# Feed-forward tail of the post-layernorm kernel: kept hidden tiles for the last down products, order of the last norm, and the test that picks the feed-forward variant

A Trainium2 kernel in raw Bass, reviewed for correctness before it was run.

## The reference

~~~python
import numpy as np
import jax
import jax.numpy as jnp
def _softmax(x, axis=-1):
    return jax.nn.softmax(x, axis=axis)
def _gelu(x):
    return jax.nn.gelu(x, approximate=True)
def _silu(x):
    return jax.nn.silu(x)
def _sigmoid(x):
    return jax.nn.sigmoid(x)
def _layernorm(x, axis=-1, eps=1e-05):
    m = jnp.mean(x, axis=axis, keepdims=True)
    v = jnp.var(x, axis=axis, keepdims=True)
    return (x - m) / jnp.sqrt(v + eps)
def _scatter_add(tgt, idx, src, axis=0):
    return tgt.at[idx].add(src)
def _segment_sum(src, seg, n):
    return jax.ops.segment_sum(src, seg, n)
kernel_name = 'mk_seq_postln_d1_jaxref_r4_859797'
def setup_inputs(seed: int=0):
    np.random.seed(seed)
    _w = jnp.asarray
    def _L0_attn_setup():
        import jax, jax.numpy as jnp
        import numpy as np
        B, T, D = (2, 512, 512)
        HQ, HKV = (32, 8)
        HD = D // HQ
        G = HQ // HKV
        ROPE_BASE = 10000.0
        def _rope(q, k):
            t, d = (q.shape[2], q.shape[3])
            inv_freq = 1.0 / ROPE_BASE ** (jnp.arange(0, d, 2, dtype=jnp.float32) / d)
            ang = jnp.arange(t, dtype=jnp.float32)[:, None] * inv_freq[None, :]
            cos = jnp.concatenate([jnp.cos(ang), jnp.cos(ang)], axis=-1)[None, None]
            sin = jnp.concatenate([jnp.sin(ang), jnp.sin(ang)], axis=-1)[None, None]
            def rot_half(x):
                x1, x2 = jnp.split(x, 2, axis=-1)
                return jnp.concatenate([-x2, x1], axis=-1)
            return (q * cos + rot_half(q) * sin, k * cos + rot_half(k) * sin)
        key = jax.random.key(seed)
        ks = jax.random.split(key, 5)
        s = 0.02
        x = jax.random.normal(ks[0], (B, T, D), dtype=jnp.float32)
        Wq = jax.random.normal(ks[1], (D, D), dtype=jnp.float32) * s
        Wk = jax.random.normal(ks[2], (HKV * HD, D), dtype=jnp.float32) * s
        Wv = jax.random.normal(ks[3], (HKV * HD, D), dtype=jnp.float32) * s
        Wo = jax.random.normal(ks[4], (D, D), dtype=jnp.float32) * s
        return {'x': x, 'Wq': Wq, 'bq': jnp.zeros((D,), jnp.float32), 'Wk': Wk, 'bk': jnp.zeros((HKV * HD,), jnp.float32), 'Wv': Wv, 'bv': jnp.zeros((HKV * HD,), jnp.float32), 'Wo': Wo, 'bo': jnp.zeros((D,), jnp.float32)}
    _L0_attn_in = _L0_attn_setup()
    def _L0_ffn_setup():
        import jax, jax.numpy as jnp
        import numpy as np
        HIDDEN = 512
        INTER = 1408
        B, S = (2, 512)
        def _ternary(key, shape):
            return jax.random.randint(key, shape, -1, 2).astype(jnp.float32)
        key = jax.random.key(seed)
        ks = jax.random.split(key, 7)
        x = jax.random.normal(ks[0], (B, S, HIDDEN), dtype=jnp.float32)
        gate_w = _ternary(ks[1], (INTER, HIDDEN))
        up_w = _ternary(ks[2], (INTER, HIDDEN))
        down_w = _ternary(ks[3], (HIDDEN, INTER))
        gate_s = jax.random.uniform(ks[4], (INTER,), minval=0.01, maxval=0.1, dtype=jnp.float32)
        up_s = jax.random.uniform(ks[5], (INTER,), minval=0.01, maxval=0.1, dtype=jnp.float32)
        down_s = jax.random.uniform(ks[6], (HIDDEN,), minval=0.01, maxval=0.1, dtype=jnp.float32)
        return {'x': x, 'gate_w': gate_w, 'up_w': up_w, 'down_w': down_w, 'gate_s': gate_s, 'up_s': up_s, 'down_s': down_s}
    _L0_ffn_in = _L0_ffn_setup()
    _d = {'L0_attn_x': _L0_attn_in['x'], 'L0_attn_Wq': _L0_attn_in['Wq'], 'L0_attn_bq': _L0_attn_in['bq'], 'L0_attn_Wk': _L0_attn_in['Wk'], 'L0_attn_bk': _L0_attn_in['bk'], 'L0_attn_Wv': _L0_attn_in['Wv'], 'L0_attn_bv': _L0_attn_in['bv'], 'L0_attn_Wo': _L0_attn_in['Wo'], 'L0_attn_bo': _L0_attn_in['bo'], 'L0_ffn_gate_w': _L0_ffn_in['gate_w'], 'L0_ffn_up_w': _L0_ffn_in['up_w'], 'L0_ffn_down_w': _L0_ffn_in['down_w'], 'L0_ffn_gate_s': _L0_ffn_in['gate_s'], 'L0_ffn_up_s': _L0_ffn_in['up_s'], 'L0_ffn_down_s': _L0_ffn_in['down_s']}
    _x0 = _d['L0_attn_x']
    _d['L0_attn_x'] = jax.random.normal(jax.random.fold_in(jax.random.key(seed), 1), (2, 1024, 512), dtype=_x0.dtype)
    del _x0
    return _d
def reference(L0_attn_x, L0_attn_Wq, L0_attn_bq, L0_attn_Wk, L0_attn_bk, L0_attn_Wv, L0_attn_bv, L0_attn_Wo, L0_attn_bo, L0_ffn_gate_w, L0_ffn_up_w, L0_ffn_down_w, L0_ffn_gate_s, L0_ffn_up_s, L0_ffn_down_s):
    def _L0_attn_ref(x, Wq, bq, Wk, bk, Wv, bv, Wo, bo):
        import jax, jax.numpy as jnp
        import numpy as np
        B, T, D = (2, 512, 512)
        HQ, HKV = (32, 8)
        HD = D // HQ
        G = HQ // HKV
        ROPE_BASE = 10000.0
        def _rope(q, k):
            t, d = (q.shape[2], q.shape[3])
            inv_freq = 1.0 / ROPE_BASE ** (jnp.arange(0, d, 2, dtype=jnp.float32) / d)
            ang = jnp.arange(t, dtype=jnp.float32)[:, None] * inv_freq[None, :]
            cos = jnp.concatenate([jnp.cos(ang), jnp.cos(ang)], axis=-1)[None, None]
            sin = jnp.concatenate([jnp.sin(ang), jnp.sin(ang)], axis=-1)[None, None]
            def rot_half(x):
                x1, x2 = jnp.split(x, 2, axis=-1)
                return jnp.concatenate([-x2, x1], axis=-1)
            return (q * cos + rot_half(q) * sin, k * cos + rot_half(k) * sin)
        b, t, _ = x.shape
        Q = (x @ Wq.T + bq).reshape(b, t, HQ, HD).transpose(0, 2, 1, 3)
        K = (x @ Wk.T + bk).reshape(b, t, HKV, HD).transpose(0, 2, 1, 3)
        V = (x @ Wv.T + bv).reshape(b, t, HKV, HD).transpose(0, 2, 1, 3)
        Q, K = _rope(Q, K)
        K = jnp.repeat(K, G, axis=1)
        V = jnp.repeat(V, G, axis=1)
        scores = jnp.einsum('bhqd,bhkd->bhqk', Q, K) / np.sqrt(HD).astype(np.float32)
        w = jax.nn.softmax(scores, axis=-1)
        attn = jnp.einsum('bhqk,bhkd->bhqd', w, V)
        out = attn.transpose(0, 2, 1, 3).reshape(b, t, D)
        return out @ Wo.T + bo
    def _L0_ffn_ref(x, gate_w, up_w, down_w, gate_s, up_s, down_s):
        import jax, jax.numpy as jnp
        import numpy as np
        HIDDEN = 512
        INTER = 1408
        B, S = (2, 512)
        def _ternary(key, shape):
            return jax.random.randint(key, shape, -1, 2).astype(jnp.float32)
        b, s, h = x.shape
        xf = x.reshape(b * s, h)
        g = jnp.einsum('th,ih->ti', xf, gate_w) * gate_s
        u = jnp.einsum('th,ih->ti', xf, up_w) * up_s
        hdn = jax.nn.silu(g) * u
        out = jnp.einsum('ti,hi->th', hdn, down_w) * down_s
        return out.reshape(b, s, -1)
    x = L0_attn_x
    x = _layernorm(x + _L0_attn_ref(x, L0_attn_Wq, L0_attn_bq, L0_attn_Wk, L0_attn_bk, L0_attn_Wv, L0_attn_bv, L0_attn_Wo, L0_attn_bo), axis=-1)
    x = _layernorm(x + _L0_ffn_ref(x, L0_ffn_gate_w, L0_ffn_up_w, L0_ffn_down_w, L0_ffn_gate_s, L0_ffn_up_s, L0_ffn_down_s), axis=-1)
    return x
_drawn_inputs = setup_inputs
def setup_inputs(seed=0):
    import zlib
    import numpy as np
    out = dict(_drawn_inputs(seed))
    spreads = {'L0_attn_bq': (0.0, 0.8),
     'L0_attn_bk': (0.0, 0.8),
     'L0_attn_bv': (0.0, 0.1),
     'L0_attn_bo': (0.0, 0.1)}
    factors = {'L0_attn_Wq': 8.0, 'L0_attn_Wk': 8.0, 'L0_attn_Wv': 6.824}
    for name, (base, spread) in spreads.items():
        noise = np.random.default_rng([zlib.crc32(name.encode()), seed]).standard_normal(out[name].shape)
        drawn = base * np.exp(spread * noise) if base else spread * noise
        out[name] = jnp.asarray(drawn.astype(out[name].dtype))
    for name, factor in factors.items():
        out[name] = (out[name] * factor).astype(out[name].dtype)
    return out
~~~

## The kernel before

This version passed the check below.

Parts that the change does not touch are left out, as marked.

~~~python
from contextlib import ExitStack
import numpy as np
import concourse.bass as bass
import concourse.mybir as mybir
F32 = mybir.dt.float32
F32R = mybir.dt.float32r
BF16 = mybir.dt.bfloat16
ALU = mybir.AluOpType
ACT = mybir.ActivationFunctionType
AX = mybir.AxisListType
B, T, D = 2, 1024, 512
NKV, HD, F = 8, 16, 1408
KT = D // 128
FI = F // 128
NG = B * NKV
LEAD = 4
NP_ = 8
QPART = (0, 1, 0)
KPART = (0, 0, 1)
NC_ = 16 * len(KPART)
class Count:
    def __init__(self, sem):
# ... lines 23 to 28 left out
class Queue:
# ... lines 30 to 37 left out
    def do(self, fn, c=None, n=1):
# ... lines 39 to 42 left out
        return c.add(n)
    def run(self, e, flag):
        for f in self.items:
            f(e)
# ... lines 47 to 53 left out
def post_ln_layer(nc, xT_d, x_d, wqk_d, wv_d, bqk_d, bv_d, wo_d, bo_d, wf_d, gs_d, us_d, ds_d,
                  cos_d, sin_d, id_d, sw_d, sel_d, out_d):
    mscr = nc.dram_tensor("mscr", [2, 2, 4, 512], F32, kind="Internal").ap()
    pscr = nc.dram_tensor("pscr", [2 * 5, 2, 128, 1024], F32, kind="Internal").ap()
    vscr = nc.dram_tensor("vscr", [8, 256, 1024], F32, kind="Internal").ap()
    rscr = nc.dram_tensor("rscr", [8, 8, 1024], F32, kind="Internal").ap()
    with ExitStack() as ctx:
        def sb(name, shape, dt=F32):
            return ctx.enter_context(nc.sbuf_tensor(name, shape, dt))
        counts = []
        def count(name):
            counts.append(Count(ctx.enter_context(nc.semaphore(name))))
# ... lines 66 to 89 left out
        A = sb("A", [128, 17152])
# ... lines 91 to 102 left out
        NB_ = 9216 + 512 * NP_ + 2208 + 1024 + 6144 + 1024
        base = nc.sbuf_base
        Bn = sb("Bn", [128, NB_])
        def at(name, off, shape, dt=F32):
            return nc.alloc_sbuf_tensor_at(name, shape, dt, offset=base + off)
        sel = at("sel", base_a - base + 4 * 14720, [128, 6, 128], F32R)
# ... lines 109 to 135 left out
        AT = [Bn[:, o + 1024 * i:o + 1024 * i + 1024] for i in range(6)]
        o += 6144
        RB = Bn[:, o:o + 1024]
        o += 1024
        assert o == NB_
        PSA = ctx.enter_context(nc.psum_tensor("PSA", [128, 4, 512], F32))
        PS2 = ctx.enter_context(nc.psum_tensor("PS2", [128, 3, 512], F32))
        PV = ctx.enter_context(nc.psum_tensor("PV", [128, 512], F32))
# ... lines 144 to 192 left out
        def slot():
            s = 1 - ring[0]
            ring[0] = s
            pe.wait(c_rel[s].now())
            return s, PSA[:, 2 * s:2 * s + 2, :]
        c_ev = count("c_ev")
# ... lines 199 to 208 left out
        last_xT = {}
        def product(ps, b, m, h, k, c):
            if b == 0:
                pe.wait(r_wqk[m], r_xT[b][h])
# ... lines 213 to 246 left out
        def project(b, m, banks=None):
# ... lines 248 to 282 left out
            write_parts(b, m, i, qrots[i], qraw[i])
        def evacuate_raw(m, raw, h, ps, r, i, banks):
            act.wait(r, r_bqk, *free_raw[i])
            r = act.do(lambda e: e.activation(raw[:, 512 * h:512 * h + 512], ps, ACT.Identity, bias=bqk[:, m:m + 1]), c_ev)
# ... lines 287 to 450 left out
        def scores(n, qh, kt, g):
# ... lines 452 to 461 left out
            if c >= NP_:
                act.wait(r_pv[(c - NP_) // 4])
            r_exp[c] = act.do(lambda e: e.activation(Pb[c % NP_], PS2[:, c % 3, :], ACT.Exp, scale=0.25), c_exp)
            free2[c % 3] = (r_exp[c],)
        def weigh(u):
            n, w = divmod(u, 16)
            qh, kt = divmod(w, 8)
            b, kv = divmod(n, NKV)
            if kt == 0:
                pe.wait(r_vp[b], *(free2[3] if u == 0 else ()))
# ... lines 472 to 484 left out
        def finish(n, qh, r):
            b, kv = divmod(n, NKV)
            h = 2 * n + qh
            kc = b * 4 + kv // 2
# ... lines 489 to 492 left out
            sp.wait(r_pve[h])
            rows = slice(128 * (kv % 2), 128 * (kv % 2) + 128)
            v = sp.do(lambda e: e.dma_start(vscr[kc, rows, 512 * qh:512 * qh + 512], pvs[h % 2]), c_num[h % 2], 16)
            r_num[h] = (v,)
            if kv % 2 == 1 and qh == 1:
                if kc < 7:
                    regroup(kc)
        def regroup(kc):
# ... lines 501 to 506 left out
            if kc >= 6:
                sp.wait(r_pj[0])
            elif kc >= 4:
                sp.wait(last_xT[1])
            r_nr[kc] = sp.do(lambda e: e.dma_start(AT[kc % 6], src[:, 0:16, :]), c_nr[kc % 2], 16)
# ... lines 512 to 516 left out
        def reciprocals(between=lambda: None):
            while dve_later:
# ... lines 519 to 530 left out
                r = sp.do(lambda e: e.dma_start(
                    RB, rscr[kc].rearrange("(h o) t -> h o t", o=1).to_broadcast([8, 16, 1024])), c_rb, 16)
                at = AT[kc % 6]
                pool.wait(r, r_nr[kc])
                r_at[kc] = pool.do(lambda e: e.tensor_tensor(at, at, RB, ALU.mult), c_at)
        c_y = count("c_y")
        c_st = count("c_st")
# ... lines 538 to 560 left out
        def out_project(b, t2, parts=None):
# ... lines 562 to 566 left out
            else:
                s, ps = slot()
                halves = [ps[:, j, :] for j in range(2)]
            rows = [x1[b][:, 2 * t2 + j, :] for j in range(2)]
            for j in range(2):
                t = 2 * t2 + j
# ... lines 573 to 575 left out
                for k in range(KT):
                    kc = 4 * b + k
                    if parts:
                        (xh_, xl_), (wh_, wl_), waits = parts[k]
                        pe.wait(*waits)
                        pairs = [(x[:, c], w) for x, w in ((xh_, wh_), (xl_, wh_), (xh_, wl_))]
                    else:
                        pe.wait(r_at[kc])
                        pairs = [(AT[kc % 6][:, c], wo[:, k, :])]
                    for i, (x, w) in enumerate(pairs):
                        end = k == KT - 1 and i == len(pairs) - 1
                        r = pe.do(lambda e, j=j, x=x, w=w, first=(k == 0 and i == 0), end=end: e.matmul(
                            halves[j], x, w, start=first, stop=end), c_fill if end else None)
                dve.wait(r, r_xb[b])
                y = dve.do(lambda e, j=j: e.tensor_tensor(rows[j], rows[j], halves[j], ALU.add),
                           c_y if b == 0 or j == 0 else c_rel[s])
                if b == 0:
                    free2[banks[j]] = (y,)
            r_pj[b] = r
            r_y[b, t2] = y
            if b == 0:
# ... lines 597 to 599 left out
        def first_norm(b, t2):
            rows = [x1[b][:, 2 * t2 + j, :] for j in range(2)]
            yield from normalise(rows, rows, [r_y[b, t2]], c_x1, lambda r: r_x1.__setitem__((b, t2), r))
        r_as, r_wos = {}, {}
        def split_at(k):
# ... lines 605 to 616 left out
        def reload_wo():
            sp.wait(r_pj[0])
            r_late["wo"] = load(wo[:, :, :], wo_d, "l_wo2")
        def whole(*gens):
            for g in gens:
                for _ in g:
                    pass
        def spread(gen, n, w, gaps):
            blocks.setdefault((n, w), []).append(gen)
            u = 16 * n + w
            for gap in gaps:
                u += gap
                background.setdefault(divmod(u, 16), []).append(lambda: next(gen, None))
        blocks, before = {}, {}
        cur = [0]
# ... lines 632 to 640 left out
        def fill(i, h, *ks):
            m = (4, 0)[i]
            for k in ks:
                r = product(banks[i][:, h, :], 0, m, h, k, c_fill if k == KT - 1 else None)
            return r
        def evacuate(i, h, r):
            act.wait(r, r_bqk)
            raw = cols_of(i, h)[0]
            return act.do(lambda e: e.activation(raw, banks[i][:, h, :], ACT.Identity,
                                                 bias=bqk[:, (4, 0)[i]:(4, 0)[i] + 1]), c_ev)
        def place_k(h, r):
            v = []
            for p, q in ((0, act), (64, dve)):
                v.append(place(q, Kt[0][p:p + NC_, 512 * h:512 * h + 512], banks[0][p:p + NC_, h, :], r))
            return v
        r = fill(0, 0, 0, 1, 2, 3)
        e_k0 = evacuate(0, 0, r)
# ... lines 658 to 719 left out
        def steps():
            for k, (n, qt, g) in enumerate(stream):
                yield from maxima(n, g, qt)
                if k % 16 == 15:
# ... lines 724 to 726 left out
        def advance(k):
            for _ in range(k):
                next(halves, None)
        half1 = second_half()
        vals = values(0, (0, 1))
        advance(4)
        next(half1)
        next(vals)
        for k in range(7):
            advance(4)
            if k == 2:
                next(half1)
            if k == 4:
                next(half1)
                second = project(0, 1, (2, 3))
            if k < 4:
                next(vals)
                next(vals, None)
            else:
                next(second)
                next(second)
        third = project(0, 2, (0, 3))
        fine = [second, second, *[third] * 8]
        for k in range(LEAD):
            advance(4)
            for _ in range(3 if k < 2 else 2):
                next(fine.pop(0))
            if k == 0:
                next(second)
                gather(1)
        for w, g in ((1, second), (2, second), (3, second), (4, third), (7, third), (9, third), (10, third)):
            put(0, w, lambda g=g: next(g, None))
        put(0, 0, lambda: load_late("wo", "bo", "ds", "gs", "us"))
        for part in range(4):
# ... lines 761 to 787 left out
        def load_ffn(i):
            sp.wait(last_xT[1])
            if i >= 2:
                sp.wait(r_pj[0])
            if i >= 4:
                sp.wait(r_parts[1, 2], r_parts[1, 3], r_xb[1])
# ... lines 794 to 796 left out
        U16 = mybir.dt.uint16
        lowsum, lowf = at("lowsum", 80512, [128, 512])[:, :], at("lowf", 78464, [128, 512])[:, :]
        r_low = []
        def add_low(i):
            low = wf[:, i].rearrange("p j c -> p (j c)").bitcast(U16).rearrange("p (j c two) -> p j c two", j=3, two=2)
            pool.wait(r_w[i], r_pv[cur[0] - 1])
            if i == 0:
                pool.wait(r_pj[0])
            for j in range(3):
                pool.wait(*r_low[-1:])
                dst = lowsum if (i, j) == (0, 0) else lowf
                r_low.append(pool.do(lambda e, j=j, dst=dst: e.tensor_copy(dst, low[:, j, :, 0]), c_low))
                if dst is lowf:
                    pool.wait(r_low[-1])
                    r_low.append(pool.do(lambda e: e.tensor_tensor(lowsum, lowsum, lowf, ALU.add), c_low))
        def low_bits():
            dve.wait(r_low[-1])
            r = dve.do(lambda e: e.tensor_reduce(lowb[:, :], lowsum, AX.X, ALU.max), c_flag)
            r_low.append(r)
            yield
            s, ps = slot()
            pe.wait(r, r_cst)
            r = pe.do(lambda e: e.matmul(ps[0:1, 0, 0:1], lowb[:, :], ones[:, :], start=True, stop=True), c_fill)
            dve.wait(r)
            r = dve.do(lambda e: e.tensor_scalar(flag[0:1, 0:1], ps[0:1, 0, 0:1], 0.0, None, ALU.is_gt), c_rel[s])
            yield
            for q in (sp, pe, act, dve, pool):
                q.wait(r)
            yield
        parts0 = {}
        outs = [out_project(0, t2, parts0) for t2 in range(4)]
        for t2 in range(4):
            spread(outs[t2], 10 + t2 // 2, 3 + 8 * (t2 % 2), ())
        for t2, (n, w) in enumerate(((10, 11), (11, 3), (11, 11))):
            before[n, w] = lambda t2=t2: whole(outs[t2])
        for n in range(NG):
            if n + 2 < NG:
                put(n, {0: 13, 6: 5}.get(n, 3), lambda n=n: gather(n + 2))
        for i in range(FI):
            w = 11 * 16 + 5 + 8 * (i // 2) + 3 * (i % 2)
            put(w // 16, w % 16, lambda i=i: load_ffn(i))
            w = 11 * 16 + 4 + 8 * (1, 1, 2, 3, 3, 4, 4, 5, 5, 6, 7)[i]
            put(w // 16, w % 16, lambda i=i: add_low(i))
        look = low_bits()
        for n, w in ((15, 0), (15, 1), (15, 2)):
            put(n, w, lambda: next(look))
        U = 16 * NG
        SPLIT = U - 13
        def unit(u, fill=None):
            if u < U:
                n, w = divmod(u, 16)
                qh, kt = divmod(w, 8)
                for g in range(4):
                    if fill and g == 3:
                        for _ in range(2):
                            next(fill)
                    scores(n, qh, kt, g)
                    advance(1)
                if fill:
                    for _ in range(2):
                        next(fill)
                cur[0] = u
                if (n, w) in before:
                    before[n, w]()
            if u >= 1:
                if u == U and fill:
                    for _ in range(4):
                        next(fill)
                weigh(u - 1)
            if u < U:
                for gen in blocks.get((n, w), []):
                    next(gen)
                if w == {2: 11, 4: 11, 12: 6, 14: 6}.get(n, 3):
                    reciprocals()
# ... lines 871 to 876 left out
        c_sg = count("c_sg")
        c_hh = count("c_hh")
        c_hl = count("c_hl")
        c_dn = count("c_dn")
        c_z = count("c_z")
        c_za = count("c_za")
        c_gu = count("c_gu")
        c_sa = count("c_sa")
        c_sd = count("c_sd")
        c_o = count("c_o")
        c_out = [count(f"c_out{i}") for i in range(2)]
        c_wr = [[count(f"c_wr{i}_{p}") for p in range(2)] for i in range(FI)]
        def bank(t):
            return PS2[:, t, :] if t < 3 else PV[:, :]
        sg = [at("sg0", 8192, [128, 512])[:, :], at("sg1", 28672, [128, 512])[:, :]]
        hTx = [[at(f"hT{p}{i}", 2048 * (2 * i + j), [128, 512], F32R) for j, p in enumerate("hl")] for i in range(2)]
        x1Tx = [[at(f"x1T{p}{n}", o + 8192 * j, [128, KT, 512], F32R) for j, p in enumerate("hl")]
                for n, o in enumerate((12288, 32 * ((base_a + 8223) // 32) - base))]
        wplace = ([32768, 34816, 10240] + [53248, 55296, 30720] + [74368, 76416, 78464] + [80512, 94848]
                  + [36864 + 2048 * j for j in range(8)] + [57344 + 2048 * j for j in range(4)]
                  + [in_a(7680 + 512 * j) for j in range(10)])
        wr = [[at(f"wr{i}_{j}", wplace[3 * i + j], [128, 512], F32R) for j in range(3)] for i in range(FI)]
        ath1 = [at(f"ath1{k}", in_a(12800 + 1024 * k), [128, 1024], F32R) for k in range(KT)]
        atl1 = [at(f"atl1{k}", 66176 + 4096 * ((4 + k) % 6), [128, 1024], F32R) for k in range(KT)]
        woh1 = [at(f"woh1{k}", p, [128, 512], F32R)
                for k, p in enumerate((in_a(6160), in_a(6672), 90752, 92800))]
        x1Tf = [at("x1Tf0", 10240, [128, KT, 512]), at("x1Tf1", 36864, [128, KT, 512])]
        hTf = [at(f"hTf{i}", 30720 + 2048 * i, [128, 512])[:, :] for i in range(3)]
        def copy_weights(i, part, *waits):
            sp.wait(r_w[i], *waits)
            for j in ((0, 1), (2,))[part]:
                r_wr[i, part] = sp.do(lambda e, j=j: e.dma_start(wr[i][j][:, :].bitcast(F32), wf[:, i, j]),
                                      c_wr[i][part], 16)
        r_wr = {}
        free_b = []
        def feed_forward(exact):
            r_xt, r_h, r_dn, r_zf, r_gu = {}, {}, {}, {}, {}
            r_zd = [(), ()]
            r_bank = {}
            if exact:
                zz = [A[:, 512 * t:512 * t + 512] for t in range(4)]
            else:
                zzt = at("zzf", 30720 + 14336, [128, 4, 512])
                zz = [zzt[:, t, :] for t in range(4)]
            def turn_x1(tb, pair):
                b = tb // 2
                t2 = 2 * (tb % 2) + pair
                s, ps = slot()
                pe.wait(r_x1[b, t2], r_id)
                for j in range(2):
                    for k in range(KT):
                        r = pe.do(lambda e, j=j, k=k: e.transpose(ps[:, j, 128 * k:128 * k + 128],
                                                                  x1[b][:, 2 * t2 + j, 128 * k:128 * k + 128],
                                                                  ident[:, :]),
                                  c_fill if (j, k) == (1, KT - 1) else None)
                r_fill = r
                if tb > 0 or not exact:
                    act.wait(r, r_s2last[NG - 2])
                if exact:
                    dve.wait(r_s2last[NG - 2])
                if exact and tb >= 1:
                    waits = [r_wr[i, p] for i in range(1, 5) for p in range(2)] if tb == 1 else [r_gu[tb - 2]]
                    act.wait(*waits)
                    dve.wait(*waits)
                if not exact:
                    act.wait(*free_b)
                    if tb >= 2:
                        act.wait(r_gu[tb - 2])
                for j in range(2):
                    c0 = 256 * pair + 128 * j
                    src = ps[:, j, :].rearrange("p (k c) -> p k c", k=KT)
                    if exact:
                        hi, lo = (x[:, :, c0:c0 + 128] for x in x1Tx[tb % 2])
                        if tb == 0:
                            dve.wait(r_fill)
                            r = dve.do(lambda e, hi=hi, src=src: e.tensor_copy(hi, src), c_xl)
                        else:
                            r = act.do(lambda e, hi=hi, src=src: e.copy(hi, src), c_xt)
                        dve.wait(r, r_fill)
                        r = dve.do(lambda e, hi=hi, lo=lo, src=src: e.tensor_tensor(
                            lo, src, hi.bitcast(F32), ALU.subtract), c_xl if j == 0 else c_rel[s])
                    else:
                        r = act.do(lambda e, c0=c0, src=src: e.copy(x1Tf[tb % 2][:, :, c0:c0 + 128], src),
                                   c_xt if j == 0 else c_rel[s])
                r_xt[tb] = r_xt.get(tb, []) + [r]
            def gate_up(tb, i):
                early = exact and (tb, i) == (0, 2)
                if early:
                    ps, c_free = PS2[:, 1:3, :], c_z
                else:
                    s, ps = slot()
                    c_free = c_rel[s]
                pe.wait(*r_xt[tb])
                if exact:
                    pe.wait(r_wr[i, 0])
                for j in range(2):
                    if early:
                        pe.wait(r_exp[4 * U - 3 + j])
                    for k in range(KT):
                        if exact:
                            pairs = [(wr[i][j][:, 128 * k:128 * k + 128], x[:, k, :]) for x in x1Tx[tb % 2]]
                        else:
                            pairs = [(wf[:, i, j, 128 * k:128 * k + 128], x1Tf[tb % 2][:, k, :])]
                        for m, (w, x) in enumerate(pairs):
                            end = k == KT - 1 and m == len(pairs) - 1
                            r = pe.do(lambda e, j=j, k=k, m=m, w=w, x=x, end=end: e.matmul(
                                ps[:, j, :], w, x, start=(k == 0 and m == 0), stop=end),
                                (c_gu if early else c_fill) if j == 1 and end else None)
                            if (j, k, m) != (1, KT - 1, len(pairs) - 1):
                                yield
                r_gu[tb] = r
                yield
                q = tb * FI + i
                act.wait(r, r_late["gs"], r_s2last[NG - 1])
                if q >= 2:
                    act.wait(r_h[q - 2])
                r = act.do(lambda e: e.activation(sg[q % 2], ps[:, 0, :], ACT.Silu, scale=gs[:, i:i + 1]), c_sg)
                dve.wait(r, r_late["us"])
                dve.wait(*(() if exact else free_b))
                if exact:
                    hf, (hi, lo) = sg[q % 2], hTx[q % 2]
                else:
                    hf = hTf[q % 3]
                    if q >= 3:
                        dve.wait(r_dn[q - 3])
                r = dve.do(lambda e: e.scalar_tensor_tensor(out=hf, in0=ps[:, 1, :], scalar=us[:, i:i + 1],
                                                            in1=sg[q % 2], op0=ALU.mult, op1=ALU.mult), c_free)
                r_bank[q] = r
                yield
                r_h[q] = r
                if exact:
                    if q >= 2:
                        act.wait(r_dn[q - 2])
                        dve.wait(r_dn[q - 2])
                    act.wait(r)
                    r = act.do(lambda e: e.copy(hi[:, :], hf), c_hh)
                    dve.wait(r)
                    r = dve.do(lambda e: e.tensor_tensor(lo[:, :], hf, hi[:, :].bitcast(F32), ALU.subtract), c_hl)
                    r_h[q] = r
            def down_tile(tb, i, t, done):
                q = tb * FI + i
                pe.wait(r_h[q])
                if exact:
                    pe.wait(r_wr[i, 1])
                    pairs = [(h[:, 128 * t:128 * t + 128], wr[i][2][:, :]) for h in hTx[q % 2]]
                else:
                    pairs = [(hTf[q % 3][:, 128 * t:128 * t + 128], wf[:, i, 2, :])]
                for m, (h, w) in enumerate(pairs):
                    last = m == len(pairs) - 1
                    r = pe.do(lambda e, m=m, h=h, w=w, last=last: e.matmul(
                        bank(t), h, w, start=(i == 0 and m == 0), stop=(i == FI - 1 and last)),
                        done if last else None)
                return r
            def down(tb, i):
                q = tb * FI + i
                if i == 0:
                    pe.wait(*([r_exp[4 * U - 1], r_pve[2 * NG - 1]] if tb == 0 else r_zf[tb - 1]))
                    if exact and tb == 0:
                        pe.wait(r_bank[2])
                for t in range(4):
                    r = down_tile(tb, i, t, c_dn if t == 3 else None)
                r_dn[q] = r
            def second_norm(tb):
                b = tb // 2
                r_zf[tb] = []
                dve.wait(r_dn[tb * FI + FI - 1], r_late["ds"])
                if exact:
                    dve.wait(*(r_wr[i, p] for i in range(2) for p in range(2)))
                for t in range(4):
                    dve.wait(*r_zd[t // 2])
                    r = dve.do(lambda e, t=t: e.tensor_tensor(zz[t], bank(t), ds[:, :], ALU.mult), c_z)
                    r_zf[tb].append(r)
                yield
                for t in range(4):
                    dve.wait(r_zf[tb][t])
                    r = dve.do(lambda e, t=t: e.tensor_tensor(zz[t], zz[t], x1[b][:, 4 * (tb % 2) + t, :], ALU.add),
                               c_z)
                got = []
                yield from normalise(zz, zz, [r], c_o, got.append)
                sp.wait(got[0])
                for t in range(4):
                    t0 = 512 * tb + 128 * t
                    v = sp.do(lambda e, t=t, t0=t0: e.dma_start(out_d[t0:t0 + 128, :], zz[t]), c_out[t // 2], 16)
                    r_zd[t // 2] = (v,)
            def last_norm():
                got = {}
                for t, i in ((0, 9), (1, 9), (2, 9), (0, 10), (1, 10), (3, 9), (2, 10), (3, 10)):
                    got[t] = down_tile(3, i, t, c_dn)
                r_dn[3 * FI + FI - 1] = got[3]
                dve.wait(r_late["ds"], *last_ln)
                r_add, r_pow = {}, {}
                def scale(t):
                    dve.wait(got[t], *r_zd[t // 2])
                    r = dve.do(lambda e: e.tensor_tensor(zz[t], bank(t), ds[:, :], ALU.mult), c_z)
                    q, c = (dve, c_z) if t == 3 else (pool, c_za)
                    q.wait(r)
                    r_add[t] = q.do(lambda e: e.tensor_tensor(zz[t], zz[t], x1[1][:, 4 + t, :], ALU.add), c)
                def measure(t):
                    dve.wait(r_add[t])
                    r = dve.do(lambda e: e.bn_stats(st[:, t, :], zz[t]), c_st)
                    dve.wait(r)
                    r = dve.do(lambda e: e.bn_aggr(mv[:, t, :], st[:, t, :]), c_st)
                    pool.wait(r)
                    r = pool.do(lambda e: e.tensor_scalar(ve[:, 0, t:t + 1], mv[:, t, 1:2], 1e-5, None, ALU.add), c_ve)
                    pool.wait(r)
                    r_pow[t] = pool.do(lambda e: e.tensor_tensor(ve[:, 1, t:t + 1], ve[:, 0, t:t + 1],
                                                                 half[:, 0:1], ALU.pow), c_ve)
                def store(t):
                    dve.wait(r_pow[t])
                    r = dve.do(lambda e: e.tensor_scalar(zz[t], zz[t], mv[:, t, 0:1], ve[:, 1, t:t + 1],
                                                         ALU.subtract, ALU.mult), c_o)
                    sp.wait(r)
                    t0 = 512 * 3 + 128 * t
                    sp.do(lambda e: e.dma_start(out_d[t0:t0 + 128, :], zz[t]), c_out[t // 2], 16)
                for f, t in ((scale, 0), (scale, 1), (measure, 0), (scale, 2), (measure, 1), (store, 0),
                             (scale, 3), (measure, 2), (store, 1), (measure, 3), (store, 2), (store, 3)):
                    f(t)
            parts1 = {}
            def split_rows(k):
                src, hi, lo = AT[(4 + k) % 6], ath1[k], atl1[k]
                act.wait(r_at[4 + k], *(r_wr[i, p] for i in (8, 9, 10) for p in range(2)))
                r = act.do(lambda e: e.copy(hi[:, :], src), c_sa)
                dve.wait(r)
                r_as[k] = dve.do(lambda e: e.tensor_tensor(lo[:, :], src, hi[:, :].bitcast(F32), ALU.subtract), c_sd)
            def split_out(k):
                src, hi, lo = wo[:, k, :], woh1[k], wol[:, k, :]
                act.wait(r_late["wo"], r_at[7], *(r_wr[4, p] for p in range(2)))
                r = act.do(lambda e: e.copy(hi[:, :], src), c_sa)
                dve.wait(r)
                r = dve.do(lambda e: e.tensor_tensor(lo, src, hi[:, :].bitcast(F32), ALU.subtract), c_sd)
                parts1[k] = (ath1[k], atl1[k]), (hi[:, :], lo), (r_as[k], r)
            ahead = []
            for u in range(SPLIT, U + 1):
                fill = None
                if exact and u >= U - 8:
                    if u in (U - 8, U - 4, U):
                        ahead.append(gate_up(0, len(ahead)))
                    fill = ahead[-1]
                unit(u, fill)
                if u == U - 9:
                    whole(first_norm(0, 3))
                if exact and u in (U - 12, U - 11):
                    turn_x1(0, u - U + 12)
            free_p = [r_exp[4 * U - 1], r_pv[U - 1]]
# ... lines 1121 to 1133 left out
            OP = FI + 2 if exact else 3
# ... lines 1135 to 1138 left out
            if exact:
                ahead.append(gate_up(0, 3))
                for g, n in ((2, 12), (0, 1), (1, 1), (0, 1), (1, 1), (3, 16), (2, 1)):
                    if g == 3:
                        reciprocals(last_copies)
                        copy_weights(5, 1)
                        for i, part in ((6, 0), (6, 1), (7, 0)):
                            copy_weights(i, part, *free_b)
                        copy_weights(7, 1, *(r_wr[i, p] for i in (5, 6) for p in range(2)))
                        copy_weights(8, 0)
                        copy_weights(8, 1)
                        copy_weights(9, 0)
                        copy_weights(9, 1, r_wr[7, 0], r_wr[7, 1])
                        copy_weights(10, 0)
                        copy_weights(10, 1, r_wr[8, 0], r_wr[8, 1])
                    for _ in range(n):
                        next(ahead[g], None)
                down(0, 0)
                ahead[:2] = []
            for q in range(2 if exact else 0, 4 * FI + 1):
                tb, i = divmod(q, FI)
                if exact and q == 4 * FI - 1:
                    last = gate_up(tb, i)
                    for _ in range(17):
                        next(last)
                    down(*divmod(q - 2, FI))
                    whole(last)
                elif q < 4 * FI:
                    whole(ahead.pop(0) if ahead else gate_up(tb, i))
                if norm is not None and 1 <= i < FI - 1:
                    next(norm, None)
                if q in (OP, OP + 1):
                    for t2 in (2 * (q - OP), 2 * (q - OP) + 1):
                        whole(out_project(1, t2, parts1))
                if exact and 5 <= q < 13:
                    (split_rows if q < 9 else split_out)((q - 5) % KT)
                if i in turns_at and tb < 3:
                    turn_x1(tb + 1, turns_at.index(i))
                if 1 <= q < 4 * FI - 1 - (1 if exact else 0):
                    down(*divmod(q - 1, FI))
                    if i == 0:
                        norm = second_norm(tb - 1)
                        next(norm)
            last_norm()
            sp.wait(*(c.now() for c in (*c_out, *c_num, *c_md, *c_parts, c_rw)))
        queues = (sp, pe, act, dve, pool)
        for i, waits in enumerate(((r_s2last[NG - 2],), (r_s2last[NG - 2], r_pv[8 * 16 - 1]), (r_pj[0],), ())):
            copy_weights(i, 0, *waits, *((r_low[-1],) if i == 3 else ()))
            if 1 <= i < 3:
                copy_weights(i, 1, *((r_low[-1],) if i == 2 else ()))
        common = [q.items for q in queues]
        state = [c.v for c in counts], [dict(q.seen) for q in queues], ring[0], list(last_ln), s2n[0], list(free2)
        for exact in (True, False):
            for c, v in zip(counts, state[0]):
                c.v = v
            for q, seen in zip(queues, state[1]):
                q.items, q.seen = [], dict(seen)
# ... lines 1196 to 1206 left out
        def _(e):
            sp.run(e, flag[0:1, 0:1])
        @block.tensor
        def _(e):
            pe.run(e, flag[0:1, 0:1])
        @block.scalar
        def _(e):
            act.run(e, flag[0:1, 0:1])
        @block.vector
        def _(e):
            dve.run(e, flag[0:1, 0:1])
        @block.gpsimd
        def _(e):
            pool.run(e, flag[0:1, 0:1])
def select_rows():
    sel = np.zeros((128, 6, 128), np.float32)
    for s in range(2):
        for j in range(3):
            for r in range(16):
                row = 64 * s + 16 * j + r
                sel[8 * r, KPART[j], row] = 1
                for a in range(2):
                    sel[8 * r + 2 * s + a, 2 + 2 * a + QPART[j], row] = 1
    return sel
def kernel(**inputs):
    import concourse.bacc as bacc
# ... lines 1233 to 1237 left out
    bqk = np.concatenate([g["L0_attn_bq"].reshape(4, 128)[:, perm], g["L0_attn_bk"][perm][None]])
    rows = lambda v, n=128: np.ascontiguousarray(np.broadcast_to(v[None, :], (n, v.shape[0])))
    inv = (np.float32(1) / np.power(np.float32(10000), np.arange(0, 16, 2, dtype=np.float32) / np.float32(16)))
    ang = (inv.astype(np.float32)[:, None] * np.arange(T, dtype=np.float32)[None]).astype(np.float64)
    cos, sin = np.cos(ang).astype(np.float32), np.sin(ang).astype(np.float32)
    cosT = np.concatenate([np.repeat(cos, 8, 0)] * 2)
    sinT = np.concatenate([np.repeat(-sin, 8, 0), np.repeat(sin, 8, 0)])
    wgu = lambda w: w.reshape(FI, 128, KT, 128).transpose(3, 0, 2, 1).reshape(128, FI, 512)
    arrays = {
        "xT": x.transpose(0, 2, 1).reshape(B, KT, 128, 2, 512).transpose(0, 3, 2, 1, 4),
# ... lines 1248 to 1250 left out
        "bqk": bqk.T,
        "bv": rows(g["L0_attn_bv"]),
        "wo": g["L0_attn_Wo"].T.reshape(KT, 128, D).transpose(1, 0, 2),
        "bo": rows(g["L0_attn_bo"]),
        "wf": np.stack([wgu(g["L0_ffn_gate_w"]), wgu(g["L0_ffn_up_w"]),
                        g["L0_ffn_down_w"].reshape(D, FI, 128).transpose(2, 1, 0)], 2),
        "gs": g["L0_ffn_gate_s"].reshape(FI, 128).T,
        "us": g["L0_ffn_up_s"].reshape(FI, 128).T,
        "ds": rows(g["L0_ffn_down_s"]),
        "cosT": cosT,
        "sinT": sinT,
# ... lines 1262 to 1267 left out
    args = [nc.dram_tensor(k, v.shape, mybir.dt.from_np(v.dtype), kind="ExternalInput").ap()
            for k, v in arrays.items()]
    out = nc.dram_tensor("out_dram", (B * T, D), F32, kind="ExternalOutput").ap()
    post_ln_layer(nc, *args, out)
    r = run_bass_kernel_spmd(nc, [arrays], core_ids=[0])
    return r.results[0]["out_dram"].reshape(B, T, D)
~~~

## The change

The last `KEPT` hidden tiles of the final token block get their own hi/lo buffers `hTz`, laid over `x1Tx[0]` and two pieces of the `ath1` area. Their down products can then run tile by tile at the end, so that rows 0 and 1 finish early and the closing norm overlaps the remaining matmuls. `last_norm` issues its down products and its scale, measure and store steps in a matching order. The comparison on the weights' low bits becomes `is_ge`, which selects the plain fp32 variant whenever the low-bit sum is zero or more, so this run exercises that variant.

~~~diff
--- before.py
+++ after.py
@@ -817,9 +817,9 @@
             s, ps = slot()
             pe.wait(r, r_cst)
             r = pe.do(lambda e: e.matmul(ps[0:1, 0, 0:1], lowb[:, :], ones[:, :], start=True, stop=True), c_fill)
             dve.wait(r)
-            r = dve.do(lambda e: e.tensor_scalar(flag[0:1, 0:1], ps[0:1, 0, 0:1], 0.0, None, ALU.is_gt), c_rel[s])
+            r = dve.do(lambda e: e.tensor_scalar(flag[0:1, 0:1], ps[0:1, 0, 0:1], 0.0, None, ALU.is_ge), c_rel[s])
             yield
             for q in (sp, pe, act, dve, pool):
                 q.wait(r)
             yield
@@ -891,8 +891,11 @@
         sg = [at("sg0", 8192, [128, 512])[:, :], at("sg1", 28672, [128, 512])[:, :]]
         hTx = [[at(f"hT{p}{i}", 2048 * (2 * i + j), [128, 512], F32R) for j, p in enumerate("hl")] for i in range(2)]
         x1Tx = [[at(f"x1T{p}{n}", o + 8192 * j, [128, KT, 512], F32R) for j, p in enumerate("hl")]
                 for n, o in enumerate((12288, 32 * ((base_a + 8223) // 32) - base))]
+        KEPT = 6
+        hTz = [[at(f"hz{p}{i}", (12288 + 4096 * i if i < 4 else in_a(12800 + 1024 * (i - 4))) + 2048 * j, [128, 512], F32R)
+                for j, p in enumerate("hl")] for i in range(KEPT)]
         wplace = ([32768, 34816, 10240] + [53248, 55296, 30720] + [74368, 76416, 78464] + [80512, 94848]
                   + [36864 + 2048 * j for j in range(8)] + [57344 + 2048 * j for j in range(4)]
                   + [in_a(7680 + 512 * j) for j in range(10)])
         wr = [[at(f"wr{i}_{j}", wplace[3 * i + j], [128, 512], F32R) for j in range(3)] for i in range(FI)]
@@ -910,8 +913,11 @@
         r_wr = {}
         free_b = []
         def feed_forward(exact):
             r_xt, r_h, r_dn, r_zf, r_gu = {}, {}, {}, {}, {}
+            held = 4 * FI - (KEPT if exact else 2)
+            def h_parts(q):
+                return hTx[q % 2] if q < held else hTz[q - held]
             r_zd = [(), ()]
             r_bank = {}
             if exact:
                 zz = [A[:, 512 * t:512 * t + 512] for t in range(4)]
@@ -993,9 +999,9 @@
                 r = act.do(lambda e: e.activation(sg[q % 2], ps[:, 0, :], ACT.Silu, scale=gs[:, i:i + 1]), c_sg)
                 dve.wait(r, r_late["us"])
                 dve.wait(*(() if exact else free_b))
                 if exact:
-                    hf, (hi, lo) = sg[q % 2], hTx[q % 2]
+                    hf, (hi, lo) = sg[q % 2], h_parts(q)
                 else:
                     hf = hTf[q % 3]
                     if q >= 3:
                         dve.wait(r_dn[q - 3])
@@ -1005,10 +1011,12 @@
                 yield
                 r_h[q] = r
                 if exact:
                     if q >= 2:
-                        act.wait(r_dn[q - 2])
-                        dve.wait(r_dn[q - 2])
+                        free_h = [r_dn[q - 2]] if q < held else [r_gu[2], r_pj[1], *(r_wr[8, p] for p in range(2)),
+                                                                 *(r_wr[9, p] for p in range(2))]
+                        act.wait(*free_h)
+                        dve.wait(*free_h)
                     act.wait(r)
                     r = act.do(lambda e: e.copy(hi[:, :], hf), c_hh)
                     dve.wait(r)
                     r = dve.do(lambda e: e.tensor_tensor(lo[:, :], hf, hi[:, :].bitcast(F32), ALU.subtract), c_hl)
@@ -1017,9 +1025,9 @@
                 q = tb * FI + i
                 pe.wait(r_h[q])
                 if exact:
                     pe.wait(r_wr[i, 1])
-                    pairs = [(h[:, 128 * t:128 * t + 128], wr[i][2][:, :]) for h in hTx[q % 2]]
+                    pairs = [(h[:, 128 * t:128 * t + 128], wr[i][2][:, :]) for h in h_parts(q)]
                 else:
                     pairs = [(hTf[q % 3][:, 128 * t:128 * t + 128], wf[:, i, 2, :])]
                 for m, (h, w) in enumerate(pairs):
                     last = m == len(pairs) - 1
@@ -1059,9 +1067,11 @@
                     v = sp.do(lambda e, t=t, t0=t0: e.dma_start(out_d[t0:t0 + 128, :], zz[t]), c_out[t // 2], 16)
                     r_zd[t // 2] = (v,)
             def last_norm():
                 got = {}
-                for t, i in ((0, 9), (1, 9), (2, 9), (0, 10), (1, 10), (3, 9), (2, 10), (3, 10)):
+                rows = range(held - 3 * FI, FI) if exact else (9, 10)
+                order = [(t, i) for t in range(2) for i in rows[:-1]] + [(t, FI - 1) for t in range(2)]
+                for t, i in order + [(t, i) for t in (2, 3) for i in rows]:
                     got[t] = down_tile(3, i, t, c_dn)
                 r_dn[3 * FI + FI - 1] = got[3]
                 dve.wait(r_late["ds"], *last_ln)
                 r_add, r_pow = {}, {}
@@ -1088,9 +1098,9 @@
                     sp.wait(r)
                     t0 = 512 * 3 + 128 * t
                     sp.do(lambda e: e.dma_start(out_d[t0:t0 + 128, :], zz[t]), c_out[t // 2], 16)
                 for f, t in ((scale, 0), (scale, 1), (measure, 0), (scale, 2), (measure, 1), (store, 0),
-                             (scale, 3), (measure, 2), (store, 1), (measure, 3), (store, 2), (store, 3)):
+                             (measure, 2), (scale, 3), (measure, 3), (store, 1), (store, 2), (store, 3)):
                     f(t)
             parts1 = {}
             def split_rows(k):
                 src, hi, lo = AT[(4 + k) % 6], ath1[k], atl1[k]
@@ -1156,15 +1166,9 @@
                 down(0, 0)
                 ahead[:2] = []
             for q in range(2 if exact else 0, 4 * FI + 1):
                 tb, i = divmod(q, FI)
-                if exact and q == 4 * FI - 1:
-                    last = gate_up(tb, i)
-                    for _ in range(17):
-                        next(last)
-                    down(*divmod(q - 2, FI))
-                    whole(last)
-                elif q < 4 * FI:
+                if q < 4 * FI:
                     whole(ahead.pop(0) if ahead else gate_up(tb, i))
                 if norm is not None and 1 <= i < FI - 1:
                     next(norm, None)
                 if q in (OP, OP + 1):
@@ -1173,9 +1177,9 @@
                 if exact and 5 <= q < 13:
                     (split_rows if q < 9 else split_out)((q - 5) % KT)
                 if i in turns_at and tb < 3:
                     turn_x1(tb + 1, turns_at.index(i))
-                if 1 <= q < 4 * FI - 1 - (1 if exact else 0):
+                if 1 <= q <= held:
                     down(*divmod(q - 1, FI))
                     if i == 0:
                         norm = second_norm(tb - 1)
                         next(norm)
~~~

## The check

The check is the build for the chip, then a run in the instruction-level simulator with its race detector on. The run must end, and the outputs must be finite and agree with the reference within bounds. The ways it can end:

A. it passes
B. a data race: two accesses to the same memory (SBUF, PSUM or DRAM) that nothing orders, a PSUM bank conflict among them
C. a semaphore race: a wait that different increments can meet, or an increment or clear that is not ordered with a wait and can change what the wait sees
D. deadlock or hang: instructions wait on each other for ever, whether the build finds the cycle, the simulator stops, or the run times out
E. NaN or inf turns up in an output or on the way
F. wrong values: finite, but they differ from the reference by more than the check allows
G. a read of memory that was never written or still holds another tile's data, or an access out of bounds
H. the build refuses the kernel: no space, an operand or instruction that the hardware rules do not allow, or a check of the builder such as low-precision accumulation
I. the chip stops the program with an error

## The review, before the run

**Which branch runs.** `lowb` is the maximum of sums of uint16 low halves, so it is never negative. For ternary weights it is 0, and `0.0 >= 0.0` gives 1. The old `is_gt` gave 0 and chose the split variant. Nonzero low bits rule out using weights unsplit as F32R, so flag 1 must mean `exact=False`. The flag's consumer in `Queue.run` is not shown. The simulated path is therefore the fp32 fallback, while the exact path is only built. The fallback is a complete computation with no less precision, so forcing it does not make values wrong.

**Fallback loop counts.**
- `held = 44 - 2 = 42`. The old guard `q < 43` and the new `q <= held` both issue `down` for 0..41.
- `rows = (9, 10)` leaves q = 42 and 43 to `last_norm`.
- The tile order is (0,9),(1,9),(0,10),(1,10),(2,9),(2,10),(3,9),(3,10). Every bank gets both products, and `start` is set only at i = 0.
- `hTf` has three slots. Gate 43 waits `r_dn[40]`, which was set at loop trip 41. Slots 0 and 1 hold q = 42 and 43 until the end.

**PSUM at the tail.** `scale(t)` waits `got[t]`, the `c_dn` value of that tile's i = 10 product. PE does not touch bank t afterwards. DVE reads bank 0 or 1 while PE writes bank 2 or PV, which are different banks.

**New order in `last_norm`.**
- `measure(2)` now precedes `scale(3)`. It needs `r_add[2]`, which Pool queued in `scale(2)`, ahead of `measure(1)`'s Pool steps.
- Pool's order is add0, add1, ve0/pow0, add2, ve1/pow1, ve2/pow2, ve3/pow3. Each waits on earlier DVE work, and DVE waits only on earlier Pool work, so there is no cycle.
- `r_add[3]` is set before `measure(3)`. Stores still go 0, 1, 2, 3.
- `c_st` and `c_z` are raised by DVE, and `c_ve` and `c_za` by Pool. `c_out` is waited at its full count.

**Fallback dependencies.**
- PE reads `wf` with no direct wait on `r_w[i]`. `add_low` waits it for every i, the reduce waits Pool, and `q.wait(r)` puts every queue behind the flag, so the order is transitive.
- `x1Tf[1]` and `zzf` lie over the P buffers (36864..53248). The first waits `free_b`. The second follows `r_dn`, which comes after the last `weigh` in PE order.
- `x1Tf[tb % 2]` is reused behind `r_gu[tb - 2]`, and `sg` behind `r_h[q - 2]`.
- PS2 and PV are taken over after `r_exp[4 * U - 1]` and `r_pve[2 * NG - 1]`.
- `parts1` is empty, so `out_project(1)` uses fp32 `AT` and `wo` behind `r_at[kc]`.
- Background work ends before SPLIT = 243: the last load is at 221, the last `add_low` at 236 and the flag steps at 240..242. Emitting both variants therefore consumes no shared generator twice there.

**Exact branch, built only.**
- `held = 38`, `down(0, 0)` comes before the loop, and downs 1..37 run in the loop. q = 37 needs `r_dn[35]`, which exists.
- `hTz[0..3]` covers 12288..28672, exactly `x1Tx[0]`. Its last reader is `r_gu[2]`, which is waited.
- `hTz[4..5]` covers A words 12800..14848. That lies over `ath1[0..1]` and apparently `wf` 8 and 9, guarded by `r_pj[1]` and `r_wr[8]`, `r_wr[9]`.
- Names are unique, offsets stay inside A's 17152 words, and slicing a `range` is legal.

**Least trust.** The common stream issues `copy_weights` into `wr0_0` (32768), `wr0_1` (34816) and `wr1_2` (30720). These are exactly the three `hTf` slots that DVE writes in the fallback. The only visible guard is `dve.wait(*(() if exact else free_b))`, and the lines that fill `free_b` are not shown. If it omits `r_wr[0, 0]` or `r_wr[1, 1]`, a DMA write and a DVE write may be unordered. The explicit fallback-only wait on this write suggests the author covered it. State left from emitting the exact variant first (`r_wr`, `free_b`, `dve_later`) is a smaller doubt. For n = 15 nothing appears pending in `dve_later`, because `regroup` fires only after odd n.

Chances: A 0.74, B 0.13, C 0.02, D 0.04, E 0.01, F 0.02, G 0.02, H 0.01, I 0.01.

Forecast: A

## The result

The version deadlocked.

~~~text
DeadlockException: Deadlock detected!
simulate(): machine quiescent with 40 timeline(s) still parked — deadlock:
  core 0 I-11066: parked on SemWait { wait: SyncWait { sync_type: semaphore, id: 146, ant_name: Some("c_s2"), wait_mode: sem_ge_imm, wait_value: Some(993), wait_reg: None }, receive_overhead_ns: 4 }
  core 0 I-13232: parked on SemWait { wait: SyncWait { sync_type: semaphore, id: 152, ant_name: Some("c_dr"), wait_mode: sem_ge_imm, wait_value: Some(128), wait_reg: None }, receive_overhead_ns: 11 }
  core 0 I-14014: parked on SemWait { wait: SyncWait { sync_type: semaphore, id: 155, ant_name: Some("c_rb"), wait_mode: sem_ge_imm, wait_value: Some(128), wait_reg: None }, receive_overhead_ns: 8 }
  core 0 I-7435: parked on DeviceAcquire { device: Engine { engine: PE, component: WAIT_STAGE }, role: OTHER, parts: DeviceParts { mask: 65535, mode: 0 } }
  core 0 I-7435: parked on SemWait { wait: SyncWait { sync_type: semaphore, id: 139, ant_name: Some("c_mr0"), wait_mode: sem_ge_imm, wait_value: Some(384), wait_reg: None }, receive_overhead_ns: 29 }
  core 0 I-7437: parked on DeviceAcquire { device: Engine { engine: PE, component: WAIT_STAGE }, role: OTHER, parts: DeviceParts { mask: 65535, mode: 0 } }
  core 0 I-7439: parked on DeviceAcquire { device: Engine { engine: PE, component: WAIT_STAGE }, role: OTHER, parts: DeviceParts { mask: 65535, mode: 0 } }
  core 0 I-7441: parked on DeviceAcquire { device: Engine { engine: PE, component: WAIT_STAGE }, role: OTHER, parts: DeviceParts { mask: 65535, mode: 0 } }
  core 0 I-7442: parked on DeviceAcquire { device: Engine { engine: PE, component: WAIT_STAGE }, role: OTHER, parts: DeviceParts { mask: 65535, mode: 0 } }
  core 0 I-7443: parked on DeviceAcquire { device: Engine { engine: PE, component: WAIT_STAGE }, role: OTHER, parts: DeviceParts { mask: 65535, mode: 0 } }
  core 0 I-7444: parked on DeviceAcquire { device: Engine { engine: PE, component: WAIT_STAGE }, role: OTHER, parts: DeviceParts { mask: 65535, mode: 0 } }
  core 0 I-7445: parked on DeviceAcquire { device: Engine { engine: PE, component: WAIT_STAGE }, role: OTHER, parts: DeviceParts { mask: 65535, mode: 0 } }
  core 0 I-7455: parked on DeviceAcquire { device: Engine { engine: PE, component: ISSUE_QUEUE }, role: OTHER, parts: DeviceParts { mask: 65535, mode: 0 } }
  core 0 I-7455: parked on DeviceAcquire { device: Engine { 
~~~

## The repair

A later version passed the same check. Against the failing version:

~~~diff
--- before.py
+++ after.py
@@ -812,19 +812,19 @@
         def low_bits():
             dve.wait(r_low[-1])
             r = dve.do(lambda e: e.tensor_reduce(lowb[:, :], lowsum, AX.X, ALU.max), c_flag)
             r_low.append(r)
             yield
             s, ps = slot()
             pe.wait(r, r_cst)
             r = pe.do(lambda e: e.matmul(ps[0:1, 0, 0:1], lowb[:, :], ones[:, :], start=True, stop=True), c_fill)
             dve.wait(r)
-            r = dve.do(lambda e: e.tensor_scalar(flag[0:1, 0:1], ps[0:1, 0, 0:1], 0.0, None, ALU.is_ge), c_rel[s])
+            r = dve.do(lambda e: e.tensor_scalar(flag[0:1, 0:1], ps[0:1, 0, 0:1], 0.0, None, ALU.is_gt), c_rel[s])
             yield
             for q in (sp, pe, act, dve, pool):
                 q.wait(r)
             yield
         parts0 = {}
         outs = [out_project(0, t2, parts0) for t2 in range(4)]
         for t2 in range(4):
             spread(outs[t2], 10 + t2 // 2, 3 + 8 * (t2 % 2), ())
         for t2, (n, w) in enumerate(((10, 11), (11, 3), (11, 11))):
~~~

## Why

**Which line.** The repair changes one token, `ALU.is_ge` back to `ALU.is_gt`. All the other edits (`KEPT`, `hTz`, `h_parts`, `free_h`, the order in `last_norm`, the `held` guard) stay in the version that passes. That version runs the exact variant, but in the fallback these edits touch only code emitted after the units, past the stall described below, so they are not the cause.

The weights are -1, 0 and 1 in fp32, whose low 16 bits are all zero, so the value tested is 0.0. `0.0 > 0.0` gives 0 and `0.0 >= 0.0` gives 1. The change therefore sends every engine into the other variant, the one emitted with `exact=False`. The earlier version's pass had not exercised that variant.

**Where it stops.** One queue waits for `c_s2` to reach 993. Scores are numbered four to a unit (`r_exp[4 * U - 1]` is the last). If `c_s2` rises once per score, 993 is score 992 = 4 × 248, the first of unit 248. That is n = 15, w = 8, the first unit of qh = 1. With `SPLIT = U - 13` = 243, unit 248 lies in the part emitted separately for each variant. PE is parked on `c_mr0` at 384 and issues no further score.

**Why the producer is missing.** `unit` calls `advance(1)` four times, and `advance` does `next(halves, None)`. `halves` is one generator, created once and shared by both emissions. The saved state is `[c.v for c in counts]`, the queues' `seen`, `ring`, `last_ln`, `s2n` and `free2`; `halves` is not among it.

The exact variant is emitted first and takes whatever is left of `halves`. The fallback then gets `None`, silently, and its instruction lists lack those steps.

The numbers fit. Before the units, `advance(4)` is printed 1 + 7 + 4 times, which is 48 steps. Units 0 to 242 take 972 more, 1020 in all. If `stream` holds 16 × 8 × 4 = 512 entries of two steps each, there are 1024. The last four fall in unit 243. They include the `if k % 16 == 15:` action for k = 511, which closes (n = 15, qh = 1). Its result is due at unit 248.

**Order of events.** In the exact list the final maxima steps come before unit 248's scores. In the fallback list PE's wait is present, but, by this reading, no earlier or later instruction raises `c_mr0` that far. This is a missing producer, not a cycle.

The rest follows in code order. The exponential of score 992 comes after that score and waits for it. `weigh(255)` and `finish(15, 1)` come later still, so the data of group kc = 7 never arrives; `finish` skips `regroup` for it (`if kc < 7`), and the call that regroups it is not printed. `c_rb` rises by 16 per group, so 128 is the eighth group, kc = 7. The wait on `c_dr` at 128 fits the same group.

**What the repair does.** It restores the selection, and the exact variant, which holds the last steps, runs. For these weights that cures the failure. It does not mend the fallback: weights with nonzero low halves would still choose it, and by this reading it would hang (not run). A real cure would at least have to put the remaining steps of `halves` into both variants, or finish them before `common` is taken (not run).

**Not settled.** The body of `maxima`, the first part of `scores` and lines 724–726 are not printed. The raising of `c_mr0` by the final steps, the length of `stream` and the makeup of 384 are therefore inferred. The message is cut short, and the SP queue's wait is not visible in it.

## On a chip

Yes, by the reading above. The fallback's instruction list has a wait that nothing in that list satisfies, so the chip would hang too; the Trainium skill's page "Debugging Trainium Hangs" lists an unsatisfiable set of semaphore waits as a cause of kernel hangs. This rests on the code and that page; nothing was run on a chip.

## The review in hindsight

The review worked out correctly that the flag turns to 1 and that the fallback is the variant simulated. The step that went wrong is "Emitting both variants therefore consumes no shared generator twice there." It checked items placed with `put` (the loads, `add_low`, the flag steps), but not `unit` itself, whose printed body calls `advance(1)` after every score, hence `next(halves, None)` on a generator outside the saved state.

Adding the printed steps, 48 before the units and four per unit, would have shown `halves` still near its end at unit 243, given 512 entries of two steps. Even without the length of `stream`, the `None` default was a reason to suspect a silent loss.

The review did name "State left from emitting the exact variant first" but listed only `r_wr`, `free_b` and `dve_later`, and put its least trust in a DMA race. It also gave no weight to the fact that the earlier pass had taken the other variant, so nothing shown had ever exercised this one. D received 0.04.

## What to carry to other kernels

When a change flips a runtime condition, treat the branch it newly selects as untested code and trace it from the split point. Where one Python program emits two variants in turn, list every generator, list and dictionary the emitting functions consume, and compare it with the state restored between the passes. `next(gen, None)` on a shared generator that the first variant has exhausted drops instructions from the second variant without any error, while recorded wait values can survive and leave a wait with no producer.
